# A change to a kernel

A Trainium2 kernel in raw Bass. Each change is traced through the code before it is run; then its result is given, and at the end why.

## The inputs

From the reference program:

~~~python
kernel_name = 'mk_gnn_ffn_d2_gnn_r8_5c246f'
~~~

The reference program's inputs, by name, type and shape:

~~~text
x: float32 [6250, 256]
src: int32 [206250]
dst: int32 [206250]
edge_weight: float32 [206250]
L0_gnn_W: float32 [256, 256]
L0_ffn_router_w1: float32 [256, 128]
L0_ffn_router_b1: float32 [128]
L0_ffn_router_w2: float32 [128, 6]
L0_ffn_router_b2: float32 [6]
L0_ffn_expert_w1: float32 [6, 256, 256]
L0_ffn_expert_b1: float32 [6, 256]
L0_ffn_expert_w2: float32 [6, 256, 256]
L0_ffn_expert_b2: float32 [6, 256]
L0_ffn_expert_w3: float32 [6, 256, 256]
L0_ffn_expert_b3: float32 [6, 256]
L1_gnn_W: float32 [2, 128, 256]
L1_gnn_b: float32 [2, 128]
L1_gnn_a: float32 [2, 256]
L1_ffn_gate_w: float32 [256, 16]
L1_ffn_gate_b: float32 [16]
L1_ffn_w1: float32 [16, 256, 512]
L1_ffn_b1: float32 [16, 512]
L1_ffn_w2: float32 [16, 512, 256]
L1_ffn_b2: float32 [16, 256]
L1_ffn_gamma: float32 [256]
L1_ffn_beta: float32 [256]
~~~

## The kernel

This version passes the check below. Parts that the changes do not touch are left out, as marked.

~~~python
from contextlib import ExitStack, contextmanager
import concourse.bass as bass
from concourse import mybir
ALU = mybir.AluOpType
ACT = mybir.ActivationFunctionType
AX = mybir.AxisListType
F32 = mybir.dt.float32
BF16 = mybir.dt.bfloat16
I32 = mybir.dt.int32
P = 128
EPS = 1e-5
SLOPE = 0.2
N, D, EDGES = 6250, 256, 206250
# ... lines 14 to 23 left out
GB = GROUP // P
RING = 8
# ... lines 26 to 49 left out
def peeled(engine, count, body):
    body(0, True)
    with engine.Fori(1, count) as i:
        body(i, False)
def each_group(engine, step):
    for k in range(RING):
        step(0, k, True)
    with engine.Fori(1, NGROUP // RING) as i:
# ... lines 58 to 70 left out
def tile_rows(dram, t):
    return dram[bass.ds(t * P, P), :]
# ... lines 73 to 76 left out
def sort_and_project(nc, sem, bank, c, a, dram):
    with ExitStack() as ctx, stage(nc, sem) as (sem, pool_sem):
        sb = lambda n, s, d: ctx.enter_context(nc.sbuf_tensor(n, s, d))
        X, ident, tri, ones, iota = c["X"], c["ident"], c["tri"], c["ones"], c["iota"]
# ... lines 81 to 153 left out
        with nc.Block() as block:
            @block.sync
            def _(sp):
# ... lines 157 to 182 left out
                with sp.Fori(0, NT // 2) as i:
# ... lines 184 to 193 left out
            def _(pool):
# ... lines 195 to 200 left out
                nc.gpsimd.memset(ident[:, :], 0.0).then_inc(pool_done, 1)
# ... lines 202 to 204 left out
                nc.gpsimd.affine_select(out=ident[:, :], in_=ident[:, :], compare_op=ALU.not_equal, fill=1.0,
# ... lines 206 to 209 left out
                with pool.Fori(0, NCHUNK // 2) as i:
                    for s in range(2):
                        pool.wait_ge(ranked, i * 2 + s + 1)
                        pool.sem_inc(turn, 1)
                        for t in range(CHUNK):
                            nc.gpsimd.indirect_dma_start(
                                sorted_edges[:, :], bass.IndirectOffsetOnAxis(pos_ring[:, s, t:t + 1], 0),
# ... lines 217 to 220 left out
            def _(dve):
# ... lines 222 to 252 left out
                link(nc.vector.tensor_tensor_scan(group_end[:, :], ones[:, 0:BUCKETS], groups[:, :], 0.0,
                                                  ALU.mult, ALU.add))
                link(nc.vector.tensor_tensor(group_start[:, :], group_end[:, :], groups[:, :], ALU.subtract))
                link(nc.vector.memset(group_start[:, NT:NT + 1], float(NGROUP)))
                link(nc.vector.scalar_tensor_tensor(run[:, :], group_start[:, :], float(GROUP), psC[:, 0:BUCKETS],
                                                    ALU.mult, ALU.add))
# ... lines 259 to 262 left out
                def rank(t0, s, wait_slot):
                    link(nc.vector.tensor_tensor(member[:, :, :], bucket_iota[:, :, :],
                                                 spread(tile_f[:, bass.ds(t0, CHUNK)], BUCKETS), ALU.is_equal))
                    link(nc.vector.tensor_copy(first_col[:, :], member[:, :, 0]))
                    link(nc.vector.tensor_tensor(member[:, :, 0], member[:, :, 0], run[:, :], ALU.add))
                    link(nc.vector.tensor_tensor_scan(ranks[:, :, :].rearrange("p b t -> p (b t)"),
                                                      carry_mask[:, :, :].rearrange("p b t -> p (b t)"),
                                                      member[:, :, :].rearrange("p b t -> p (b t)"), 0.0,
                                                      ALU.mult, ALU.add))
                    link(nc.vector.tensor_copy(member[:, :, 0], first_col[:, :]))
                    nc.vector.tensor_copy(run[:, :], ranks[:, :, CHUNK - 1])
                    link(nc.vector.tensor_tensor(own[:, :, :], member[:, :, :], ranks[:, :, :], ALU.mult))
# ... lines 275 to 278 left out
                    nc.vector.tensor_copy(rec_ring[:, s, :, :], rec[:, bass.ds(t0, CHUNK), :]).then_inc(ranked, 1)
                RANK_LINKS = 7
                dve.wait_ge(x_in, 32)
                def step(i, first):
                    steps.enter(i, 2 * RANK_LINKS + 2 * 3 + 2, 0 if first else 1)
                    for s in range(2):
# ... lines 285 to 297 left out
                        nc.vector.tensor_scalar(xn[:, s, :], X[:, i * 2 + s, :], moments[:, s, 0:1],
                                                rstd[:, s:s + 1], ALU.subtract, ALU.mult).then_inc(xn_ready, 1)
                step(0, True)
                steps.leave(1)
                with dve.Fori(1, NT // 2) as i:
# ... lines 303 to 312 left out
                nc.vector.tensor_scalar(xn[:, 0, :], X[:, t, :], moments[:, 0, 0:1],
                                        rstd[:, 0:1], ALU.subtract, ALU.mult).then_inc(xn_ready, 1)
                with dve.Fori(NT // 2, NCHUNK // 2) as i:
# ... lines 316 to 319 left out
            def _(act):
# ... lines 321 to 335 left out
                with act.Fori(1, NT // 2) as i:
# ... lines 337 to 340 left out
            def _(pe):
                pe.wait_ge(consts_set, 6)
                pe.wait_ge(w_in, 16)
                for k in range(KD):
                    for o in range(KD):
                        last = nc.tensor.transpose(psW[:, k, o * P:(o + 1) * P], Wn[:, o, k * P:(k + 1) * P],
                                                   ident[:, :])
# ... lines 348 to 353 left out
                def step(t, s, first):
# ... lines 355 to 357 left out
                    for k in range(KD):
                        last = nc.tensor.transpose(psT[s][:, k, :], xn[:, s, k * P:(k + 1) * P], ident[:, :])
# ... lines 360 to 369 left out
                with pe.Fori(1, NT // 2) as i:
# ... lines 371 to 373 left out
def gather_sum0(nc, sem, bank, c, dram):
    with ExitStack() as ctx, stage(nc, sem) as (sem, pool_sem):
# ... lines 376 to 379 left out
        rows = sb("b_rows", [P, RING, GB, D], F32)
        spot = sb("b_spot", [P, RING, GB, P], F32)
        rec_in = [sem(f"b_rec_in{k}") for k in range(RING)]
        rows_in = [pool_sem(f"b_rows_in{k}") for k in range(RING)]
# ... lines 384 to 388 left out
        with nc.Block() as block:
            @block.sync
            def _(sp):
                def load(i, k, first):
                    if not first:
                        sp.wait_ge(summed, i * RING + (k + 1 - RING))
                    sp.dma_start(rec[:, k, :, :].rearrange("p e c -> p (e c)"),
                                 dram["sorted_edges"][bass.ds((i * RING + k) * GROUP, GROUP), :].rearrange(
# ... lines 397 to 399 left out
            def _(pool):
                def gather(i, k, first):
                    pool.wait_ge(rec_in[k], i * 16 + 16)
                    pool.sem_inc(turn, 1)
                    for e in range(GB):
                        nc.gpsimd.indirect_dma_start(
                            rows[:, k, e, :], None, dram["table0"][:, :],
                            bass.IndirectOffsetOnAxis(rec[:, k, e, 2:3], 0)).then_inc(rows_in[k], 16)
                each_group(pool, gather)
            @block.vector
            def _(dve):
                def build(i, k):
                    dve.wait_ge(rec_in[k], i * 16 + 16)
                    for e in range(GB):
                        last = nc.vector.tensor_scalar(spot[:, k, e, :], iota[:, :], rec_f[:, k, e, 0:1],
                                                       rec_f[:, k, e, 1:2], ALU.is_equal, ALU.mult)
                    last.then_inc(spot_ready, 1)
                def add(i, k, very_first=False):
                    dve.wait_ge(summed, i * RING + (k + 1))
                    if not very_first:
                        dve.wait_ge(added, i * RING + k)
                    dve.sem_inc(turn, 1)
                    t = dve.value_load(tid[0:1, bass.ds(i * RING + k, 1)], min_val=0, max_val=NT - 1)
                    nc.vector.tensor_tensor(X[:, bass.ds(t, 1), :].rearrange("p a d -> p (a d)"),
                                            X[:, bass.ds(t, 1), :].rearrange("p a d -> p (a d)"),
                                            bank[k % RING][:, 0:D], ALU.add).then_inc(added, 1)
                def step(i, k, first):
                    build(i, k)
                    if not first or k >= LAG:
                        add(i, k - LAG, first and k == LAG)
                each_group(dve, step)
                for k in range(NGROUP % RING - LAG, NGROUP % RING):
                    add(NGROUP // RING, k)
            @block.tensor
            def _(pe):
                def total(i, k, first):
                    pe.wait_ge(spot_ready, i * RING + (k + 1))
                    if not first:
                        pe.wait_ge(added, i * RING + (k + 1 - RING))
                    pe.wait_ge(rows_in[k], (i + 1) * (16 * GB))
                    for e in range(GB):
                        last = nc.tensor.matmul(bank[k][:, 0:D], spot[:, k, e, :], rows[:, k, e, :],
                                                start=(e == 0), stop=(e == GB - 1))
                    last.then_inc(summed, 1)
                each_group(pe, total)
def blocks_of(experts, ring):
    n = (2 * NT * P + experts * (P - 1)) // P
    return -(-n // ring) * ring
MOE = [
    {"E": 6, "widths": [D, 256, 256, D], "ring": 4, "ahead": 2, "blocks": blocks_of(6, 4), "softmax": True,
     "router_w1": "L0_ffn_router_w1", "router_b1": "L0_ffn_router_b1", "router_w2": "L0_ffn_router_w2",
     "router_b2": "L0_ffn_router_b2", "w": ["L0_ffn_expert_w1", "L0_ffn_expert_w2", "L0_ffn_expert_w3"],
     "b": ["L0_ffn_expert_b1", "L0_ffn_expert_b2"], "b_last": "L0_ffn_expert_b3"},
    {"E": 16, "widths": [D, 512, D], "ring": 3, "ahead": 1, "blocks": blocks_of(16, 3), "softmax": False,
     "router_w2": "L1_ffn_gate_w", "router_b2": "L1_ffn_gate_b", "w": ["L1_ffn_w1", "L1_ffn_w2"],
     "b": ["L1_ffn_b1"], "b_last": "L1_ffn_b2"},
]
BLOCKS_MAX = max(m["blocks"] for m in MOE)
LOT = 7
NLOT = NT // LOT
assert NLOT * LOT == NT
def before(s, ring):
    same = [q for q in range(LOT) if q % ring == s % ring]
    return s - ring if s >= ring else same[-1] - LOT
def after(engine, sem, count):
# ... lines 465 to 480 stand in the diff
def norm_all(nc, dve, link, steps, turn, X, stats, moments, mr, var_ready, dev_ready):
    with dve.Fori(0, NLOT) as i:
        steps.enter(i, 3)
        for s in range(LOT):
            last = nc.vector.bn_stats(stats[:, s, :], X[:, i * LOT + s, :])
        link(last)
        dve.sem_inc(turn, 1)
        for s in range(LOT):
            last = nc.vector.bn_aggr(moments[:, s, :], stats[:, s, :])
        link(last)
        dve.sem_inc(turn, 1)
        link(nc.vector.tensor_copy(mr[:, bass.ds(i * LOT, LOT), :], moments[:, :, :]))
        dve.sem_inc(turn, 1)
    steps.leave(NLOT)
    nc.vector.tensor_scalar(mr[:, :, 1], mr[:, :, 1], EPS, None, ALU.add).then_inc(var_ready, 1)
    dve.wait_ge(dev_ready, 1)
    link(nc.vector.reciprocal(mr[:, :, 1], mr[:, :, 1]))
def route(nc, sem, bank, c, a, dram, layer, m):
    E = m["E"]
    L = layer
    hidden = "router_w1" in m
    with ExitStack() as ctx, stage(nc, sem) as (sem, pool_sem):
        sb = lambda n, s, d: ctx.enter_context(nc.sbuf_tensor(f"r{L}_{n}", s, d))
        X, ident, tri, ones = c["X"], c["ident"], c["tri"], c["ones"]
        gates, gates_by, pos, eid = m["gates"], m["gates_by"], m["pos"], m["eid"]
        stats = sb("stats", [P, LOT, 6], F32)
        moments = sb("moments", [P, LOT, 2], F32)
        mr = sb("mr", [P, NT, 2], F32)
        xn = sb("xn", [P, LOT, D], F32)
        xT = sb("xT", [P, LOT, KD, P], F32)
        w1 = sb("w1", [P, KD, P], F32)
        b1 = sb("b1", [P, 1], F32)
        w2 = sb("w2", [P, KD, E], F32)
        b2 = sb("b2", [P, E], F32)
        rh = sb("rh", [P, LOT, P], F32)
        logits = sb("logits", [P, NT, E], F32)
        tmp = sb("tmp", [P, NT, E], F32)
        hot = [sb(f"hot{k}", [P, NT, E], F32) for k in range(2)]
        eno = sb("eno", [P, NT, E], F32)
        top = sb("top", [P, 4, NT], F32)
        member = sb("member", [P, E, 2 * NT], F32)
        ranks = sb("ranks", [P, E, 2 * NT], F32)
        carry_mask = sb("carry_mask", [P, E, 2 * NT], F32)
        run = sb("run", [P, 6, E], F32)
        blocks_i = sb("blocks_i", [P, 2, E], I32)
        block_no = sb("block_no", [P, 1], F32)
        past = sb("past", [P, E], F32)
        eid_f = sb("eid_f", [P, 1], F32)
        eid_i = sb("eid_i", [P, 1], I32)
        consts_set = sem(f"r{L}_consts_set")
        w_in = sem(f"r{L}_w_in")
        var_ready = sem(f"r{L}_var_ready")
        dev_ready = sem(f"r{L}_dev_ready")
        dve_done = sem(f"r{L}_dve_done")
        turn = sem(f"r{L}_turn")
        xn_ready = sem(f"r{L}_xn_ready")
        xn_out = [sem(f"r{L}_xn_out{s}") for s in range(LOT)]
        x_turned = sem(f"r{L}_x_turned")
        xT_ready = sem(f"r{L}_xT_ready")
        h_summed = sem(f"r{L}_h_summed")
        rh_ready = sem(f"r{L}_rh_ready")
        l_summed = sem(f"r{L}_l_summed")
        l_ready = sem(f"r{L}_l_ready")
        exp_asked = sem(f"r{L}_exp_asked")
# ... lines 545 to 557 left out
        with nc.Block() as block:
            @block.sync
            def _(sp):
# ... lines 561 to 569 left out
                with sp.Fori(0, NLOT) as i:
# ... lines 571 to 578 left out
                for s in range(LOT):
                    sp.wait_ge(xn_out[s], 16 * NLOT)
            @block.gpsimd
            def _(pool):
# ... lines 583 to 587 left out
            def _(dve):
# ... lines 589 to 593 left out
                def norm(i, s):
                    after(dve, xn_out[s], i * 16)
                    after(dve, x_turned, i * LOT + (s + 1 - LOT))
                    dve.sem_inc(turn, 1)
                    nc.vector.tensor_scalar(xn[:, s, :], X[:, i * LOT + s, :], mr[:, bass.ds(i * LOT + s, 1), 0],
                                            mr[:, bass.ds(i * LOT + s, 1), 1], ALU.subtract,
                                            ALU.mult).then_inc(xn_ready, 1)
                def logit(i, s):
                    dve.wait_ge(l_summed, i * LOT + (s + 1))
                    dve.sem_inc(turn, 1)
                    nc.vector.tensor_tensor(logits[:, bass.ds(i * LOT + s, 1), :].rearrange("p a e -> p (a e)"),
                                            psL[s % LOT % RH], b2[:, :], ALU.add).then_inc(l_ready, 1)
                dve.wait_ge(w_in, 16 * NW)
                each_tile(dve, [(norm, 0), (logit, LOGIT_LAG + 1)])
# ... lines 608 to 610 left out
                if m["softmax"]:
# ... lines 612 to 617 left out
                    link(nc.vector.tensor_tensor(logits[:, :, :], tmp[:, :, :], widen(top[:, 1, :], E), ALU.mult))
                for k in range(2):
                    link(nc.vector.tensor_reduce(top[:, k, :], v[:, :, :], AX.X, ALU.max))
                    link(nc.vector.tensor_tensor(tmp[:, :, :], v[:, :, :], widen(top[:, k, :], E), ALU.is_equal))
                    link(nc.vector.tensor_tensor(tmp[:, :, :], tmp[:, :, :], eno[:, :, :], ALU.mult))
                    link(nc.vector.tensor_reduce(top[:, 2, :], tmp[:, :, :], AX.X, ALU.min))
                    link(nc.vector.tensor_tensor(hot[k][:, :, :], eno[:, :, :], widen(top[:, 2, :], E), ALU.is_equal))
                    if k == 0:
                        link(nc.vector.scalar_tensor_tensor(v[:, :, :], hot[0][:, :, :], -3.0e38, v[:, :, :],
                                                            ALU.mult, ALU.add))
# ... lines 628 to 630 left out
                link(nc.vector.reciprocal(gates[:, 0, :], top[:, 3, :]))
                link(nc.vector.tensor_tensor(gates[:, 1, :], gates[:, 0, :], top[:, 2, :], ALU.mult))
                link(nc.vector.tensor_tensor(tmp[:, :, :], hot[0][:, :, :], widen(gates[:, 0, :], E), ALU.mult))
                link(nc.vector.tensor_tensor(gates_by[:, :, :], hot[1][:, :, :], widen(gates[:, 1, :], E), ALU.mult))
# ... lines 635 to 646 left out
                link(nc.vector.tensor_tensor_scan(run[:, 2, :], ones[:, 0:E], run[:, 1, :], 0.0, ALU.mult, ALU.add))
                link(nc.vector.tensor_tensor(run[:, 3, :], run[:, 2, :], run[:, 1, :], ALU.subtract))
                link(nc.vector.scalar_tensor_tensor(run[:, 4, :], run[:, 3, :], float(P), psC[:, 0:E], ALU.mult, ALU.add))
# ... lines 650 to 654 left out
                link(nc.vector.tensor_tensor_scan(ranks[:, :, :].rearrange("p e t -> p (e t)"),
                                                  carry_mask[:, :, :].rearrange("p e t -> p (e t)"),
                                                  member[:, :, :].rearrange("p e t -> p (e t)"), 0.0,
                                                  ALU.mult, ALU.add))
                link(nc.vector.tensor_copy(member[:, :, 0], run[:, 5, :]))
                link(nc.vector.tensor_tensor(member[:, :, :], member[:, :, :], ranks[:, :, :], ALU.mult))
# ... lines 661 to 665 left out
            def _(act):
# ... lines 667 to 670 left out
                def turned(i, s):
                    act.wait_ge(x_turned, i * LOT + (s + 1))
                    after(act, h_summed if hidden else l_summed, i * LOT + (s + 1 - LOT))
                    nc.scalar.activation(xT[:, s, :, :], psT[s % RT], ACT.Copy).then_inc(xT_ready, 1)
                def relu(i, s):
                    q = s % LOT
                    act.wait_ge(h_summed, i * LOT + (s + 1))
                    after(act, l_summed, i * LOT + (s + 1 - LOT))
                    nc.scalar.activation(rh[:, q, :], psH[q % RH], ACT.Relu, bias=b1[:, 0:1]).then_inc(rh_ready, 1)
                each_tile(act, [(turned, 0)] + [(relu, H_LAG)] * hidden)
# ... lines 681 to 685 left out
            def _(pe):
                pe.wait_ge(w_in, 16 * NW)
                def bank_free(sm, i, s, ring):
                    after(pe, sm, i * LOT + (s + 1 - s % LOT + before(s % LOT, ring)))
                def turn_x(i, s):
                    pe.wait_ge(xn_ready, i * LOT + (s + 1))
                    bank_free(xT_ready, i, s, RT)
                    for k in range(KD):
                        last = nc.tensor.transpose(psT[s % RT][:, k, :], xn[:, s, k * P:(k + 1) * P], ident[:, :])
# ... lines 695 to 715 left out
                each_tile(pe, [(turn_x, 0)] + [(sum_h, H_LAG)] * hidden + [(sum_l, LOGIT_LAG)])
# ... lines 717 to 720 left out
def experts(nc, sem, bank, c, a, dram, layer, m):
    E, widths = m["E"], m["widths"]
# ... lines 723 to 726 left out
    with ExitStack() as ctx, stage(nc, sem) as (sem, pool_sem):
        sb = lambda n, s, d: ctx.enter_context(nc.sbuf_tensor(f"e{L}_{n}", s, d))
        ident, pos, eid = c["ident"], m["pos"], m["eid"]
# ... lines 730 to 748 left out
        turned = sem(f"e{L}_turned")
# ... lines 750 to 761 left out
        with nc.Block() as block:
            @block.sync
            def _(sp):
                for n in range(NL - 1):
                    sp.dma_start(brow[n][:, :], a[m["b"][n]].rearrange("e (k p) -> (e k) p", p=P)).then_inc(b_in, 16)
                with sp.Fori(0, NLOT) as i:
# ... lines 768 to 778 left out
                with sp.Fori(0, ITER - 1) as i:
                    for s in range(BR):
                        sp.wait_ge(turned, i * U + (s + 1))
# ... lines 782 to 789 left out
            def _(pool):
                with pool.Fori(0, NLOT) as i:
                    for s in range(LOT):
                        pool.wait_ge(xr_in[s], i * 16 + 16)
                        pool.sem_inc(turn, 1)
                        for k in range(2):
                            nc.gpsimd.indirect_dma_start(
                                dram["sent"][:, :], bass.IndirectOffsetOnAxis(pos_ring[:, s, k:k + 1], 0),
                                xr[:, s, :], None).then_inc(sent[s], 16)
                for s in range(LOT):
                    pool.wait_ge(sent[s], 32 * NLOT)
                pool.sem_inc(all_sent, 1)
            @block.vector
            def _(dve):
                pos_by_tile = pos[:, :, :].rearrange("p k t -> p t k")
                def places(i, first):
                    for s in range(LOT):
# ... lines 807 to 809 left out
                        nc.vector.tensor_copy(pos_ring[:, s, :], pos_by_tile[:, bass.ds(i * LOT + s, 1), :].rearrange(
                            "p a k -> p (a k)")).then_inc(pos_ready, 1)
                peeled(dve, NLOT, places)
# ... lines 813 to 821 left out
            def _(act):
# ... lines 823 to 830 left out
                def body(i, first):
                    es = []
                    for u, (n, s) in enumerate(UNITS):
                        act.wait_ge(turned, i * U + (u + 1))
                        if n == 0:
# ... lines 836 to 839 left out
                            es.append(act.value_load(eid[0:1, bass.ds(i * BR + s, 1)], min_val=0, max_val=E - 1))
                        else:
                            act.sem_inc(turn, 1)
                            for k in range(widths[n] // P):
                                last = nc.scalar.activation(
                                    hT[:, s, k, :], psT[s][:, k * P:(k + 1) * P], ACT.Relu,
                                    bias=B[n - 1][:, bass.ds(es[s], 1), k])
# ... lines 847 to 849 left out
            def _(pe):
                pe.wait_ge(b_in, 16 * (NL - 1))
                for n in range(NL - 1):
                    nc.tensor.transpose(psB[n][:, 0:NB[n]], brow[n][:, :],
                                        ident[0:NB[n], 0:NB[n]]).then_inc(b_turned, 1)
# ... lines 855 to 857 left out
                def expert_of(i, s):
                    return pe.value_load(eid[0:1, bass.ds(i * BR + s, 1)], min_val=0, max_val=E - 1)
                def turn_rows(i, u):
# ... lines 861 to 866 left out
                    for k in range(widths[n] // P):
                        last = nc.tensor.transpose(psT[s][:, k * P:(k + 1) * P], src[:, k * P:(k + 1) * P],
                                                   ident[:, :])
                    last.then_inc(turned, 1)
                def product(i, u, expert, first=False):
# ... lines 872 to 876 left out
                    for k in range(K):
                        last = nc.tensor.matmul(psZ[s][:, 0:widths[n + 1]], hT[:, s, k, :],
                                                W[n][:, bass.ds(expert, 1), k, :].rearrange("p a f -> p (a f)"),
# ... lines 880 to 894 left out
def combine(nc, sem, bank, c, a, dram, layer, m, out=None):
    E = m["E"]
    L = layer
    final = out is not None
    with ExitStack() as ctx, stage(nc, sem) as (sem, pool_sem):
        sb = lambda n, s, d: ctx.enter_context(nc.sbuf_tensor(f"c{L}_{n}", s, d))
        X, ident, ones = c["X"], c["ident"], c["ones"]
        gates, gates_by, pos = m["gates"], m["gates_by"], m["pos"]
        pos_ring = sb("pos_ring", [P, LOT, 2], I32)
        yr = sb("yr", [P, LOT, 2, D], F32)
        bl = sb("bl", [E, D], F32)
        gT = sb("gT", [E, LOT, P], F32)
        gs = sb("gs", [P, LOT, E], F32)
# ... lines 908 to 915 left out
        rows_in = [pool_sem(f"c{L}_rows_in{s}") for s in range(LOT)]
        gs_ready = sem(f"c{L}_gs_ready")
        turned = sem(f"c{L}_turned")
# ... lines 919 to 928 left out
        psG = bank[0]
        psB = [bank[1 + r][:, 0:D] for r in range(2)]
        if final:
# ... lines 932 to 935 left out
            xn_in = [sem(f"c{L}_xn_in{s}") for s in range(LOT)]
# ... lines 937 to 940 left out
        else:
# ... lines 942 to 968 left out
            row_out = [sem(f"c{L}_row_out{s}") for s in range(LOT)]
# ... lines 970 to 973 left out
        NW = 3 if final else 6
        def whole(i, s):
            return X[:, bass.ds(i * LOT + s, 1), :].rearrange("p a d -> p (a d)")
        def normed(i, s):
            return w[:, s % LOT, :] if final else whole(i, s)
        with nc.Block() as block:
            @block.sync
            def _(sp):
                sp.dma_start(bl[:, :], a[m["b_last"]]).then_inc(w_in, 16)
                if final:
# ... lines 984 to 986 left out
                    def load(i, s):
                        after(sp, first_added, i * LOT + (s + 1 - LOT))
                        sp.dma_start(y[:, s, :], tile_rows(dram["xn"], i * LOT + s)).then_inc(xn_in[s], 16)
                    def store(i, s):
                        sp.wait_ge(tile_done, i * LOT + (s + 1))
                        t = i * LOT + s
                        if isinstance(t, int) and t == NT - 1:
                            sp.dma_start(out[t * P:N, :], X[0:LAST, t, :]).then_inc(stored, 16)
                        else:
                            sp.dma_start(tile_rows(out, t), whole(i, s)).then_inc(stored, 16)
                    each_tile(sp, [(load, 0), (store, LOT)])
                    sp.wait_ge(stored, 16 * NT)
                else:
                    sp.dma_start(W[:, :, :], a["L1_gnn_W"].rearrange("h d f -> d h f")).then_inc(w_in, 16)
                    sp.dma_start(arow[:, :], a["L1_gnn_a"].rearrange("h (s d) -> (h s) d", s=2)).then_inc(w_in, 16)
                    sp.dma_start(brow[:, :], a["L1_gnn_b"]).then_inc(w_in, 16)
                    sp.wait_ge(b_set, 1)
                    for h in range(2):
                        sp.dma_start(bias[0:1, h * HW:h * HW + HD], a["L1_gnn_b"][h:h + 1, :]).then_inc(w_in, 16)
                    def store_row(i, s):
                        sp.wait_ge(row_ready, i * LOT + (s + 1))
                        sp.dma_start(tile_rows(dram["table1"], i * LOT + s), row[:, s % LOT, 0:ROW1]
                                     ).then_inc(row_out[s % LOT], 16)
                    def store_scores(i, s):
                        sp.wait_ge(ss_ready, i * LOT + (s + 1))
                        sp.dma_start(dram["source_score"][bass.ds(i * LOT + s, 1), :].rearrange(
                            "t (h n) -> (t h) n", h=2), ss[:, s % LOT, :]).then_inc(row_out[s % LOT], 16)
                    each_tile(sp, [(store_row, 0), (store_scores, 1)])
                    for s in range(LOT):
                        sp.wait_ge(row_out[s], 32 * NLOT)
            @block.gpsimd
            def _(pool):
                with pool.Fori(0, NLOT) as i:
                    for s in range(LOT):
                        pool.wait_ge(pos_ready, i * LOT + (s + 1))
                        pool.sem_inc(turn, 1)
                        for k in range(2):
                            nc.gpsimd.indirect_dma_start(
                                yr[:, s, k, :], None, dram["made"][:, :],
                                bass.IndirectOffsetOnAxis(pos_ring[:, s, k:k + 1], 0)).then_inc(rows_in[s], 16)
            @block.vector
            def _(dve):
                pos_by_tile = pos[:, :, :].rearrange("p k t -> p t k")
                def place(i, s):
                    nc.vector.tensor_copy(pos_ring[:, s % LOT, :], pos_by_tile[:, bass.ds(i * LOT + s, 1), :].rearrange(
                        "p a k -> p (a k)")).then_inc(pos_ready, 1)
                for s in range(LOT):
                    place(0, s)
                nc.vector.memset(eps[:, :], EPS).then_inc(eps_set, 1)
                if not final:
                    nc.vector.memset(bias[:, :], 1.0).then_inc(b_set, 1)
                    nc.vector.memset(WX[:, :, :], 0.0).then_inc(wx_set, 1)
                    dve.wait_ge(wx_set, 1)
                    dve.wait_ge(a_turned, 1)
                    nc.vector.tensor_copy(aT[:, :], psX[:, 0:4]).then_inc(a_ready, 1)
                    dve.wait_ge(b_turned, 1)
                    nc.vector.tensor_copy(bT[:, :], psX[:, 0:2]).then_inc(a_ready, 1)
                    dve.wait_ge(w_in, 16 * NW)
                    for h in range(2):
                        dve.wait_ge(ab_summed, h + 1)
                        for which, col in ((1, ROW1 - 2), (0, ROW1)):
                            nc.vector.tensor_copy(bias[0:1, col + h:col + h + 1], psX[0:1, which:which + 1])
                            for k in range(KD):
                                last = nc.vector.tensor_copy(WX[:, k, col + h:col + h + 1],
                                                             psX[:, 16 * (k + 1) + which:16 * (k + 1) + which + 1])
                        last.then_inc(w_ready, 1)
                    for h in range(2):
                        dve.wait_ge(w_turned, h + 1)
                        nc.vector.tensor_copy(WX[:, :, h * HW:h * HW + HD], psX[:, 0:D].rearrange(
                            "p (k n) -> p k n", k=KD)).then_inc(w_ready, 1)
# ... lines 1057 to 1069 stand in the diff
                    dve.sem_inc(turn, 1)
                    nc.vector.scalar_tensor_tensor(normed(i, s), yr[:, s % LOT, 1, :],
                                                   gates[:, 1, bass.ds(i * LOT + s, 1)], normed(i, s), ALU.mult,
                                                   ALU.add).then_inc(second_added, 1)
                def expert_bias(i, s):
                    dve.wait_ge(second_added, i * LOT + (s + 1))
                    dve.sem_inc(turn, 1)
                    place(i, s + LOT)
                    dve.wait_ge(summed, i * LOT + (s + 1))
                    dve.sem_inc(turn, 1)
                    nc.vector.tensor_tensor(normed(i, s), psB[s % LOT % 2], normed(i, s), ALU.add).then_inc(added, 1)
                def take_stats(i, s):
                    dve.wait_ge(added, i * LOT + (s + 1))
                    dve.sem_inc(turn, 1)
                    nc.vector.bn_stats(stats[:, s % LOT, :], normed(i, s)).then_inc(stats_ready, 1)
                def aggregate(i, s):
                    dve.wait_ge(stats_ready, i * LOT + (s + 1))
                    dve.sem_inc(turn, 1)
                    nc.vector.bn_aggr(moments[:, s % LOT, :], stats[:, s % LOT, :]).then_inc(var_ready, 1)
                def invert(i, s):
                    q = s % LOT
                    dve.wait_ge(dev_ready, i * LOT + (s + 1))
                    nc.vector.reciprocal(rstd[:, q:q + 1], dev[:, q:q + 1]).then_inc(inv_ready, 1)
                def norm(i, s):
                    q = s % LOT
                    dve.wait_ge(inv_ready, i * LOT + (s + 1))
                    after(dve, x_turned, i * LOT + (s + 1 - LOT))
                    dve.sem_inc(turn, 1)
                    nc.vector.tensor_scalar(xn[:, q, :], whole(i, s), moments[:, q, 0:1], rstd[:, q:q + 1],
                                            ALU.subtract, ALU.mult).then_inc(xn_ready, 1)
                def center(i, s):
                    q = s % LOT
                    nc.vector.scalar_tensor_tensor(w[:, q, :], w[:, q, :], moments[:, q, 0:1], gamma[:, :],
                                                   ALU.subtract, ALU.mult).then_inc(centered, 1)
                def scale(i, s):
                    q = s % LOT
                    dve.wait_ge(inv_ready, i * LOT + (s + 1))
                    dve.wait_ge(centered, i * LOT + (s + 1))
                    dve.sem_inc(turn, 1)
                    nc.vector.scalar_tensor_tensor(whole(i, s), w[:, q, :], rstd[:, q:q + 1], whole(i, s),
                                                   ALU.mult, ALU.add).then_inc(scaled, 1)
                def shift(i, s):
# ... lines 1112 to 1120 stand in the diff
                def gates_of(i, s):
                    after(act, turned, i * LOT + (s + 1 - LOT))
                    act.sem_inc(turn, 1)
                    nc.scalar.activation(gs[:, s, :], gates_by[:, bass.ds(i * LOT + s, 1), :].rearrange(
                        "p a e -> p (a e)"), ACT.Copy).then_inc(gs_ready, 1)
                def gates_turned(i, s):
                    act.wait_ge(turned, i * LOT + (s + 1))
                    after(act, summed, i * LOT + (s + 1 - LOT))
                    nc.scalar.activation(gT[:, s % LOT, :], psG[0:E, 0:P], ACT.Copy).then_inc(gT_ready, 1)
                def root(i, s):
                    q = s % LOT
                    act.wait_ge(var_ready, i * LOT + (s + 1))
                    after(act, inv_ready, i * LOT + (s + 1 - LOT))
                    nc.scalar.activation(dev[:, q:q + 1], moments[:, q, 1:2], ACT.Sqrt,
                                         bias=eps[:, 0:1]).then_inc(dev_ready, 1)
                def x_copied(i, s):
                    act.wait_ge(x_turned, i * LOT + (s + 1))
                    after(act, projected, i * LOT + (s + 1 - LOT))
                    nc.scalar.activation(xT[:, s % LOT, :, :], psT[s % LOT % 2], ACT.Copy).then_inc(xT_ready, 1)
# ... lines 1140 to 1152 stand in the diff
                if not final:
                    nc.tensor.transpose(psX[:, 0:4], arow[:, :], ident[0:4, 0:4]).then_inc(a_turned, 1)
                    pe.wait_ge(a_ready, 1)
                    nc.tensor.transpose(psX[:, 0:2], brow[:, :], ident[0:2, 0:2]).then_inc(b_turned, 1)
                    pe.wait_ge(a_ready, 2)
                    for h in range(2):
                        if h:
                            pe.wait_ge(w_ready, h)
                        nc.tensor.matmul(psX[0:1, 0:2], bT[:, h:h + 1], aT[:, 2 * h:2 * h + 2], start=True, stop=True)
                        for k in range(KD):
                            last = nc.tensor.matmul(psX[:, 16 * (k + 1):16 * (k + 1) + 2], W[:, h, k * P:(k + 1) * P],
                                                    aT[:, 2 * h:2 * h + 2], start=True, stop=True)
                        last.then_inc(ab_summed, 1)
                    for h in range(2):
                        pe.wait_ge(w_ready, 2 + h)
                        for k in range(KD):
                            last = nc.tensor.transpose(psX[:, k * P:(k + 1) * P], W[:, h, k * P:(k + 1) * P],
                                                       ident[:, :])
                        last.then_inc(w_turned, 1)
                    pe.wait_ge(w_ready, 4)
                def bank_free(sm, i, s, ring):
                    after(pe, sm, i * LOT + (s + 1 - s % LOT + before(s % LOT, ring)))
# ... lines 1175 to 1181 stand in the diff
                    bank_free(added, i, s, 2)
                    nc.tensor.matmul(psB[q % 2], gT[:, q, :], bl[:, :], start=True, stop=True).then_inc(summed, 1)
                def turn_x(i, s):
                    q = s % LOT
                    pe.wait_ge(xn_ready, i * LOT + (s + 1))
                    bank_free(xT_ready, i, s, 2)
                    for k in range(KD):
                        last = nc.tensor.transpose(psT[q % 2][:, k, :], xn[:, q, k * P:(k + 1) * P], ident[:, :])
                    last.then_inc(x_turned, 1)
                def project(i, s):
                    q = s % LOT
                    pe.wait_ge(xT_ready, i * LOT + (s + 1))
                    bank_free(row_ready, i, s, 2)
                    for k in range(KD):
                        nc.tensor.matmul(psR[q % 2], xT[:, q, k, :], WX[:, k, :], start=(k == 0), stop=False)
                    nc.tensor.matmul(psR[q % 2], ones[0:1, :], bias[0:1, :], start=False,
                                     stop=True).then_inc(projected, 1)
                def turn_scores(i, s):
# ... lines 1200 to 1207 stand in the diff
        iota, tid = c["iota"], c["tid"]
        rec = sb("rec", [P, RING, GB, REC], I32)
        rec_f = rec[:, :, :, :].bitcast(F32)
        rows = sb("rows", [P, RING, GB, ROW1], F32)
        spot = sb("spot", [P, RING, GB, P], F32)
        scaled = sb("scaled", [P, RING, GB, 2, P], F32)
        ss = sb("ss", [P, RING, 2, P], F32)
        picked = sb("picked", [P, GB, 2, P], F32)
        own = sb("own", [P, RING, GB, 2], F32)
        score = sb("score", [P, RING, GB, 2], F32)
        leaky = sb("leaky", [P, RING, GB, 2], F32)
        e_ = sb("e", [P, RING, GB, 2], F32)
        last_rows = sb("last_rows", [P, 1], F32)
        rec_in = [sem(f"g_rec_in{k}") for k in range(RING)]
        ss_in = [sem(f"g_ss_in{k}") for k in range(RING)]
        rows_in = [pool_sem(f"g_rows_in{k}") for k in range(RING)]
        pad_set = sem("g_pad_set")
        acc_set = sem("g_acc_set")
        spot_ready = sem("g_spot_ready")
        own_ready = sem("g_own_ready")
        score_ready = sem("g_score_ready")
        leaky_ready = sem("g_leaky_ready")
        e_ready = sem("g_e_ready")
        scaled_ready = sem("g_scaled_ready")
        summed = sem("g_summed")
        added = sem("g_added")
        turn = sem("g_turn")
        SCORE_LAG, ADD_LAG = 2, 5
        with nc.Block() as block:
            @block.sync
            def _(sp):
                def load(i, k, first):
                    if not first:
                        sp.wait_ge(summed, i * RING + (k + 1 - RING))
                    sp.dma_start(rec[:, k, :, :].rearrange("p e c -> p (e c)"),
                                 dram["sorted_edges"][bass.ds((i * RING + k) * GROUP, GROUP), :].rearrange(
                                     "(p e) c -> p (e c)", p=P)).then_inc(rec_in[k], 16)
                    t = sp.value_load(tid[0:1, bass.ds(i * RING + k, 1)], min_val=0, max_val=NT - 1)
                    sp.dma_start(ss[:, k, :, :].rearrange("p h n -> p (h n)"),
                                 dram["source_score"][bass.ds(t, 1), :].to_broadcast([P, 2 * P])
                                 ).then_inc(ss_in[k], 16)
                each_group(sp, load)
            @block.gpsimd
            def _(pool):
                nc.gpsimd.memset(last_rows[:, :], 1.0).then_inc(pad_set, 1)
                pool.wait_ge(pad_set, 1)
                nc.gpsimd.affine_select(out=last_rows[:, :], in_=last_rows[:, :], compare_op=ALU.is_ge, fill=0.0,
                                        base=-LAST, pattern=[[0, 1]], channel_multiplier=1).then_inc(pad_set, 1)
                def gather(i, k, first):
                    pool.wait_ge(rec_in[k], i * 16 + 16)
                    pool.sem_inc(turn, 1)
                    for e in range(GB):
                        nc.gpsimd.indirect_dma_start(
                            rows[:, k, e, :], None, dram["table1"][:, :],
                            bass.IndirectOffsetOnAxis(rec[:, k, e, 2:3], 0)).then_inc(rows_in[k], 16)
                each_group(pool, gather)
            @block.vector
            def _(dve):
                nc.vector.memset(acc[:, :, :], 0.0).then_inc(acc_set, 1)
                dve.wait_ge(pad_set, 2)
                dve.wait_ge(acc_set, 1)
                for h in range(2):
                    nc.vector.tensor_copy(acc[:, NT - 1, h * HW + HD:h * HW + HW],
                                          last_rows[:, :]).then_inc(acc_set, 1)
                dve.wait_ge(acc_set, 3)
# ... lines 1273 to 1278 left out
                def pick(i, k, very_first):
# ... lines 1280 to 1282 left out
                    for e in range(GB):
                        for h in range(2):
                            last = nc.vector.scalar_tensor_tensor(picked[:, e, h, :], iota[:, :],
                                                                  rec_f[:, k, e, 0:1], ss[:, k, h, :], ALU.is_equal,
                                                                  ALU.mult, accum_out=own[:, k, e, h:h + 1])
                    last.then_inc(own_ready, 1)
                def rate(i, k):
                    q = k % RING
                    dve.wait_ge(own_ready, i * RING + (k + 1))
                    dve.wait_ge(rows_in[q], (i + (0 if k < 0 else 1)) * (16 * GB))
                    nc.vector.tensor_tensor(score[:, q, :, :], own[:, q, :, :],
                                            rows[:, q, :, ROW1 - 2:ROW1], ALU.add).then_inc(score_ready, 1)
                def leak(i, k):
                    q = k % RING
                    dve.wait_ge(score_ready, i * RING + (k + 1))
                    nc.vector.scalar_tensor_tensor(leaky[:, q, :, :], score[:, q, :, :], SLOPE, score[:, q, :, :],
                                                   ALU.mult, ALU.max).then_inc(leaky_ready, 1)
                def add(i, k, very_first=False):
# ... lines 1301 to 1304 left out
                    t = dve.value_load(tid[0:1, bass.ds(i * RING + k, 1)], min_val=0, max_val=NT - 1)
                    at = acc[:, bass.ds(t, 1), :].rearrange("p a d -> p (a d)")
# ... lines 1307 to 1325 left out
            def _(act):
                def scale(i, k, first):
                    act.wait_ge(leaky_ready, i * RING + (k + 1))
                    nc.scalar.activation(e_[:, k, :, :], leaky[:, k, :, :], ACT.Exp, scale=-1.0).then_inc(e_ready, 1)
                    act.wait_ge(e_ready, i * RING + (k + 1))
                    act.wait_ge(spot_ready, i * RING + (k + 1))
                    for e in range(GB):
                        for h in range(2):
                            last = nc.scalar.activation(scaled[:, k, e, h, :], spot[:, k, e, :], ACT.Copy,
                                                        scale=e_[:, k, e, h:h + 1])
                    last.then_inc(scaled_ready, 1)
                each_group(act, scale)
            @block.tensor
            def _(pe):
                def total(i, k, first):
# ... lines 1341 to 1343 left out
                    pe.wait_ge(rows_in[k], (i + 1) * (16 * GB))
                    for e in range(GB):
                        for h in range(2):
                            last = nc.tensor.matmul(bank[k][:, h * HW:(h + 1) * HW], scaled[:, k, e, h, :],
                                                    rows[:, k, e, h * HW:(h + 1) * HW], start=(e == 0 and h == 0),
# ... lines 1349 to 1351 left out
def finish_heads(nc, sem, c, acc):
    with ExitStack() as ctx, stage(nc, sem) as (sem, pool_sem):
        sb = lambda n, s, d: ctx.enter_context(nc.sbuf_tensor(f"f_{n}", s, d))
        X = c["X"]
# ... lines 1356 to 1363 left out
        with nc.Block() as block:
            @block.vector
            def _(dve):
# ... lines 1367 to 1370 left out
                def divide(i, s):
                    link(nc.vector.reciprocal(inv[:, :, :], by_head[:, bass.ds(i * LOT, LOT), :, HD]))
                    dve.sem_inc(turn, 1)
                    for t in range(LOT):
                        last = nc.vector.tensor_tensor(mean[:, s, t, :, :], by_head[:, i * LOT + t, :, 0:HD],
                                                       widen(inv[:, t, :], HD), ALU.mult)
# ... lines 1377 to 1379 left out
                def grow(i, s):
# ... lines 1381 to 1386 left out
                    xs = X[:, bass.ds(i * LOT, LOT), :].rearrange("p t d -> p (t d)")
                    link(nc.vector.scalar_tensor_tensor(xs, mean[:, s, :, :, :].rearrange("p t h n -> p (t h n)"), -1.0,
                                                        xs, ALU.add, ALU.add))
                for i in range(NLOT):
# ... lines 1391 to 1393 left out
                grow(NLOT - 1, (NLOT - 1) % 2)
            @block.scalar
            def _(act):
                for i in range(NLOT):
                    act.wait_ge(low_ready, i + 1)
                    nc.scalar.activation(low[:, i % 2, :, :, :], low[:, i % 2, :, :, :], ACT.Exp).then_inc(exp_ready, 1)
def build(nc, a, out):
    with ExitStack() as ctx:
# ... lines 1402 to 1405 left out
        bank = [ctx.enter_context(nc.psum_tensor(f"bank{b}", [P, 512], F32)) for b in range(8)]
        dram = {
# ... lines 1408 to 1413 left out
            "eid": nc.dram_tensor("dram_eid", (P,), I32).ap(),
            "group_tile": nc.dram_tensor("group_tile", (-(-NGROUP // P) * P,), I32).ap(),
        }
        c = {
            "X": sb("X", [P, NT, D], F32),
            "ident": sb("ident", [P, P], F32),
# ... lines 1420 to 1426 left out
        for layer in range(2):
# ... lines 1428 to 1431 left out
            with ExitStack() as inner:
                m = dict(MOE[layer])
                tensor = lambda n, s, d: inner.enter_context(nc.sbuf_tensor(f"m{layer}_{n}", s, d))
                dram["made"] = nc.dram_tensor(f"dram_made{layer}", (m["blocks"] * P, D), F32).ap()
                m["gates"] = tensor("gates", [P, 2, NT], F32)
# ... lines 1437 to 1461 left out
~~~

## The check

Each version is built for the chip and then run in the instruction-level simulator with its race detector on. The run must end, and the outputs must be finite and agree with the reference within bounds. A version can fail by a data race, a semaphore race, a deadlock, NaN or inf, wrong values, a read of memory that it has not written, or a refusal by the build. The simulator fills memory that was never written with NaN and refuses most reads of bytes that still belong to an earlier tile.

## Change 1, to the kernel above

~~~diff
--- before.py
+++ after.py
@@ -465,16 +465,18 @@
     if not isinstance(count, int) or count > 0:
         engine.wait_ge(sem, count)
 def each_tile(engine, jobs):
+    longest = max(lag for _, lag in jobs)
     def lot(i):
         for s in range(LOT):
             for job, lag in jobs:
                 if not isinstance(i, int) or i * LOT + s >= lag:
                     job(i, s - lag)
-    lot(0)
-    lot(1)
-    with engine.Fori(2, NLOT) as i:
+    peel = 1 + -(-longest // LOT)
+    for i in range(peel):
         lot(i)
-    for s in range(max(lag for _, lag in jobs)):
+    with engine.Fori(peel, NLOT) as i:
+        lot(i)
+    for s in range(longest):
         for job, lag in jobs:
             if s < lag:
                 job(NLOT, s - lag)
@@ -1057,13 +1059,14 @@
                 else:
                     dve.wait_ge(w_in, 16 * NW)
                 def first_row(i, s):
-                    dve.wait_ge(rows_in[s], i * 32 + 32)
+                    q = s % LOT
+                    dve.wait_ge(rows_in[q], (i + s // LOT) * 32 + 32)
                     if final:
-                        dve.wait_ge(xn_in[s], i * 16 + 16)
+                        dve.wait_ge(xn_in[q], (i + s // LOT) * 16 + 16)
                         after(dve, scaled, i * LOT + (s + 1 - LOT))
                     dve.sem_inc(turn, 1)
-                    nc.vector.scalar_tensor_tensor(normed(i, s), yr[:, s, 0, :], gates[:, 0, bass.ds(i * LOT + s, 1)],
-                                                   y[:, s, :] if final else whole(i, s), ALU.mult,
+                    nc.vector.scalar_tensor_tensor(normed(i, s), yr[:, q, 0, :], gates[:, 0, bass.ds(i * LOT + s, 1)],
+                                                   y[:, q, :] if final else whole(i, s), ALU.mult,
                                                    ALU.add).then_inc(first_added, 1)
                 def second_row(i, s):
                     dve.wait_ge(first_added, i * LOT + (s + 1))
@@ -1112,9 +1115,9 @@
                     dve.wait_ge(scaled, i * LOT + (s + 1))
                     dve.sem_inc(turn, 1)
                     nc.vector.tensor_tensor(whole(i, s), whole(i, s), beta[:, :], ALU.add).then_inc(tile_done, 1)
-                ends = [(shift, 7), (scale, 6), (invert, 5), (center, 5)] if final else [(norm, 6), (invert, 5)]
-                each_tile(dve, ends + [(aggregate, 4), (take_stats, 3), (expert_bias, 2), (second_row, 1),
-                                       (first_row, 0)])
+                ends = [(shift, 9), (scale, 8), (invert, 7), (center, 7)] if final else [(norm, 9), (invert, 8)]
+                each_tile(dve, ends + [(aggregate, 6), (take_stats, 5), (expert_bias, 4), (second_row, 3),
+                                       (first_row, 2)])
             @block.scalar
             def _(act):
                 act.wait_ge(eps_set, 1)
@@ -1140,13 +1143,13 @@
                 def rows(i, s):
                     q = s % LOT
                     act.wait_ge(projected, i * LOT + (s + 1))
-                    after(act, row_out[q], (i - 1 if s < 0 else i) * 32)
+                    after(act, row_out[q], (i + s // LOT) * 32)
                     nc.scalar.activation(row[:, q, :], psR[q % 2], ACT.Copy).then_inc(row_ready, 1)
                 def source_scores(i, s):
                     act.wait_ge(s_turned, i * LOT + (s + 1))
                     nc.scalar.activation(ss[:, s % LOT, :], psS, ACT.Copy).then_inc(ss_ready, 1)
-                ends = [] if final else [(x_copied, 5), (rows, 6), (source_scores, 7)]
-                each_tile(act, [(gates_of, 0), (gates_turned, 1), (root, 4)] + ends)
+                ends = [(root, 6)] if final else [(source_scores, 15), (rows, 13), (x_copied, 11), (root, 7)]
+                each_tile(act, ends + [(gates_turned, 2), (gates_of, 0)])
             @block.tensor
             def _(pe):
                 pe.wait_ge(w_in, 16 * NW)
@@ -1175,7 +1178,7 @@
                 def turn_gates(i, s):
                     pe.wait_ge(gs_ready, i * LOT + (s + 1))
                     bank_free(gT_ready, i, s, 1)
-                    nc.tensor.transpose(psG[0:E, 0:P], gs[:, s, :], ident[:, :]).then_inc(turned, 1)
+                    nc.tensor.transpose(psG[0:E, 0:P], gs[:, s % LOT, :], ident[:, :]).then_inc(turned, 1)
                 def sum_biases(i, s):
                     q = s % LOT
                     pe.wait_ge(gT_ready, i * LOT + (s + 1))
@@ -1200,8 +1203,8 @@
                     pe.wait_ge(row_ready, i * LOT + (s + 1))
                     bank_free(ss_ready, i, s, 1)
                     nc.tensor.transpose(psS, row[:, s % LOT, ROW1:WIDE], ident[:, :]).then_inc(s_turned, 1)
-                ends = [] if final else [(turn_x, 5), (project, 6), (turn_scores, 7)]
-                each_tile(pe, [(turn_gates, 0), (sum_biases, 1)] + ends)
+                ends = [] if final else [(turn_scores, 14), (project, 12), (turn_x, 10)]
+                each_tile(pe, ends + [(sum_biases, 3), (turn_gates, 1)])
 def gather_heads(nc, sem, bank, c, dram, acc):
     with ExitStack() as ctx, stage(nc, sem) as (sem, pool_sem):
         sb = lambda n, s, d: ctx.enter_context(nc.sbuf_tensor(f"g_{n}", s, d))
~~~

### Trace

1. Hunks in order.
   - `each_tile`: `peel = 1 + ceil(longest / LOT)` Python lots, then `Fori(peel, NLOT)`, then `longest` epilogue steps. It also serves `route`.
   - `first_row`: slot `q = s % LOT`; thresholds on `rows_in[q]` and `xn_in[q]`; buffers `yr`, `y`.
   - DVE lags: final all +2; otherwise norm 9, invert 8, the rest +2.
   - `rows`: the `row_out[q]` threshold.
   - ACT: new lags, and oldest jobs come first.
   - `turn_gates`: `gs[:, s % LOT, :]`.
   - PE: new lags, and oldest jobs come first.

2. Does `each_tile` still run every tile once, with legal waits? N = 6250 gives NT = 49, and LOT = 7 gives NLOT = 7.
   - ACT non-final, longest 15: peel = 4, lots 0 to 3 are Python, Fori covers 4 to 6, and the epilogue runs s = 0..14.
   - Lag 15: lot 2, s = 1 is the first (15 >= 15), giving tile 0. At i = 4, s = 0 the tile is 13. The last loop trip gives 48 - 15 = 33. The epilogue gives 49 + s - 15 = 34..48. Nothing is missed or repeated.
   - Lag 2 in the epilogue runs only for s = 0, 1, giving tiles 47 and 48.
   - PE longest 14: peel 3. DVE longest 9: peel 3. SP longest 7 (final) or 1: peel 2.
   - `after` drops only Python counts that are not positive. In the PE loop at i = 3 the lag-14 job has bank count 21 - 14 = 7, which is positive.
   - In `route`, ACT without a hidden layer has longest 0 and peel 1. At i = 1, s = 0 the count is 7 + 1 - 7 = 1, again positive.
   - The final store's special case needs Python t = 48: epilogue `job(NLOT, -1)` gives the integer 48.

3. Are the `first_row` thresholds right for negative s? With lag 2, s runs over -2..4. At i = 3, s = -2 the tile is 19, q = 5, and 19 is in lot 2. The threshold is `(3 - 1) * 32 + 32` = 96, three lots of two 16-increments. At s = 0 the tile is 21 and the threshold is 128. In the epilogue at i = 7, s = -1: tile 48, q = 6, threshold 224 = 7 * 32. `xn_in` gives 112 = 7 * 16. The full count of every issued DMA is awaited, which the Trainium skill's DMA page requires. `second_row` already uses `s % LOT`.

4. Can `yr` or `pos_ring` be overwritten early? `place(i, s + LOT)` sits in `expert_bias` after `second_added` for tile t, and `first_row(t)` waited for both gathers. The pool cannot gather tile t + 7 before that `pos_ready` increment. Tiles placed still range up to 55, the same set as before, since `expert_bias` runs for all 49 tiles under either lag; the size of `pos` is in left-out lines and the index set does not move.

5. Is `rows` right at lag 13? s runs over -13..-7. Tile 13 comes at lot 3, s = -8: q = 6, `3 + (-2)` = 1, threshold 32, which is lot 0's row store and score store of slot 6. Tile 14 (s = -7): 3 - 1 = 2, threshold 64, q = 0. Tile 0 at lot 1, s = -7: 0, dropped. Two DMAs share the semaphore, but neither of the tile's own stores can be issued before `row_ready` or `ss_ready`, so 32 per lot means both earlier ones ended. This also frees `ss[q]` for the later `source_scores`. PE's read of `row[q]` in `turn_scores(t-7)` is covered: `source_scores(t-7)` at iteration t + 8 waits `s_turned` before `rows(t)` at t + 13.

6. Do the non-final engines wait on each other in a cycle? Take iteration n on each.
   - PE `turn_scores(n-14)`: row from ACT iteration n-1; `bank_free` ring 1 needs `ss_ready` of n-15, ACT's first job of n, which needs PE n-1.
   - PE `project(n-12)`: xT from ACT n-1. Ring 2 at q = 0 needs tile n-13 (`before(0,2)` = -1), from ACT `rows(n-13)` in n, which needs `projected` from PE n-1.
   - PE `turn_x(n-10)`: xn from DVE n-1 (norm lag 9); the q = 0 case needs `x_copied(n-11)` in ACT n, fed by PE n-1.
   - PE `sum_biases(n-3)`: gT from ACT n-1; the q = 0 case needs `expert_bias(n-4)` in DVE n, which needs `summed` from PE n-1.
   - PE `turn_gates(n-1)`: gs from ACT n-1; gT of n-2 from ACT n, fed by PE n-1.
   - ACT `root(n-7)`: aggregate is at DVE n-1. DVE `invert(n-8)`: root is at ACT n-1.
   - DVE `first_row(n-2)`: its position comes from `expert_bias(n-9)`, iteration n-5.
   - ACT `rows(n-13)` needs stores of tile n-20. SP reaches that score store after `store_row(n-19)`, produced at ACT n-6.
   Every edge goes to an earlier iteration or to a job whose inputs are earlier, so no cycle forms.

7. Final layer. ACT `root(n-6)` needs `aggregate(n-6)` in the same DVE iteration. Before it DVE runs `invert(n-7)`, needing ACT n-1, then closes. `first_row(n-2)` needs `load(n-2)`. SP issues that after `store(n-10)`, which waits `shift(n-10)`, DVE iteration n-1. `first_row(t)` waits `scaled` for t-7, done at iteration t + 1, one before t + 2. No circular wait.

8. Are rings of seven still long enough?
   - `moments[q]`: written for t + 7 at t + 13; last reads are norm at t + 9 or center at t + 7, both before `take_stats(t+7)` at t + 12, whose `stats_ready` `aggregate` waits for, and `root`'s read ended before `invert` passed `dev_ready`.
   - `rstd[q]`: invert(t+7) is at t + 15, its reader norm(t) at t + 9; the one-step gap is the old one.
   - `dev`: `inv_ready` of t-7. `gs`: `turned` of t-7. `gT`: `summed` of t-7. `xT`: `projected` of t-7. `xn`: `x_turned` of t-7. All name the preceding owner by tile number, so lag does not shift them.
   - Does `center`, with no wait of its own, read finished moments? It follows `invert` of the same tile, whose `dev_ready` implies `var_ready`.

9. `turn_gates` at lag 1 has s = -1: tile 7i-1, slot 6. `gates_of` wrote `gs[:, 6, :]` for it, and `gs_ready` count i*7 confirms it. `first=0` lag keeps `gates_of` at s >= 0.

10. PSUM: `psG` and `psB` are visible in banks 0, 1 and 2; the homes of `psT`, `psR`, `psS` and `psX` are left out. Each reuse remains guarded by its reader's completion semaphore, and PE passes `w_ready` 4 before tile work. The PSUM page forbids unsynchronised access to one bank and quadrant; the printed waits still order each ring.

11. No printed wait, slot or count breaks. The riskiest new access is the ACT write of `row[:, q, :]` with s down to -13, closed by `after(act, row_out[q], (i + s // LOT) * 32)`. The forecast is a pass, with residual risk in the unprinted bank assignments.

Verdict before the run: it passes the check (chance of passing: 90 in 100).

### Result

The version passed the check.

## Why change 1 passed

A near version failed with a data race:

~~~text
RaceCondition: Single-core race (core 0)
READ(c1_moments) without proper synchronization with prior op WRITE(c1_moments) which is DVE instruction #12889, but this READ is only synchronized with DVE instructions through #12888.
Prior Instruction I-11427 : DVE BNStatsAggregate out=[dt.float32@c1_moments_set:[[14, 128], [1, 2]]] in=[dt.float32@c1_stats_set:[[42, 128], [1, 6]]]  update:S[c1_var_ready]++1
[cut]
~~~

From that version to this one:

~~~diff
--- before.py
+++ after.py
@@ -1116,5 +1116,5 @@
                     dve.sem_inc(turn, 1)
                     nc.vector.tensor_tensor(whole(i, s), whole(i, s), beta[:, :], ALU.add).then_inc(tile_done, 1)
-                ends = [(shift, 9), (scale, 8), (center, 7), (invert, 7)] if final else [(norm, 9), (invert, 8)]
+                ends = [(shift, 9), (scale, 8), (invert, 7), (center, 7)] if final else [(norm, 9), (invert, 8)]
                 each_tile(dve, ends + [(aggregate, 6), (take_stats, 5), (expert_bias, 4), (second_row, 3),
                                        (first_row, 2)])
~~~

The easiest place to break was `center`, which has no wait of its own. It reads `moments[:, q, 0:1]`, written by `bn_aggr` in `aggregate` with `.then_inc(var_ready, 1)`. In the final layer both `center` and `invert` have lag 7, so list order decides which DVE executes first.

Here `(invert, 7), (center, 7)` puts `dve.wait_ge(dev_ready, i * LOT + (s + 1))` ahead of `center` for the same tile. `dev_ready` is incremented by ACT's `root`, which first waits `act.wait_ge(var_ready, i * LOT + (s + 1))`. DVE therefore learns through ACT that its own `bn_aggr` completed.

The near version had `(center, 7), (invert, 7)`. `center` then ran when DVE had made no `dev_ready` wait for the same tile. The message names exactly that: a read of `c1_moments` against `BNStatsAggregate` #12889, which updates `c1_var_ready`, while the read is "only synchronized with DVE instructions through #12888".

The deciding rule is that program order on DVE does not make a read-after-write safe. The message enforces it, and the Trainium skill's VectorE page says the same: DRAIN between ops does not protect such a read, a semaphore does. The near version was not run on a chip.

The trace in hindsight. Step 8 decided it: "`center`, with no wait of its own", is covered because `invert` precedes it and "`dev_ready` implies `var_ready`". The near version's race confirms that this order is needed.

Step 8 also has a false count: it puts the next `rstd` write, "invert(t+7) is at t + 15", against "norm(t) at t + 9", which fits the non-final lags, but calls this "the one-step gap is the old one". The gap is 6; the old one, invert at t + 12 and norm at t + 6, is also 6.

Step 10 rested on left-out bank assignments. The pass settles them, and the cycle question of steps 6 and 7, for the simulator only. Step 11 named the `row` write as riskiest; the near run points to `center`.

To carry over. When a job list is re-lagged or reordered, check each job that has no wait of its own: find which earlier job's wait on the same engine proves its same-engine input complete, and for the same tile.
